# A change to a kernel

A Trainium2 kernel in Tile. Each change is traced through the code before it is run; then its result is given, and at the end why.

## The inputs

From the reference program:

~~~python
kernel_name = 'mk_decoder_preln_d2_seqx_r4_5f9f77'
~~~

The reference program's inputs, by name, type and shape:

~~~text
x: float32 [8, 112, 512]
ctx_2048: float32 [8, 375, 512]
mask_BxS2_ik0: int32 [8, 375]
mask_BxS2_bk0: bool [8, 375]
L0_attn_wq: float32 [512, 512]
L0_attn_bq: float32 [512]
L0_attn_wk: float32 [512, 512]
L0_attn_bk: float32 [512]
L0_attn_wv: float32 [512, 512]
L0_attn_bv: float32 [512]
L0_attn_wo: float32 [512, 512]
L0_attn_bo: float32 [512]
L0_xattn_Wq: float32 [512, 512]
L0_xattn_bq: float32 [512]
L0_xattn_Wk: float32 [512, 512]
L0_xattn_bk: float32 [512]
L0_xattn_Wv: float32 [512, 512]
L0_xattn_bv: float32 [512]
L0_xattn_Wo: float32 [512, 512]
L0_xattn_bo: float32 [512]
L0_xattn_ln_gamma: float32 [512]
L0_xattn_ln_beta: float32 [512]
L0_xattn_residual_scale: float32 []
L0_ffn_ln1_w: float32 [512]
L0_ffn_ln2_w: float32 [512]
L0_ffn_Wq: float32 [512, 4096]
L0_ffn_Wk: float32 [512, 512]
L0_ffn_Wv: float32 [512, 512]
L0_ffn_Wo: float32 [4096, 512]
L0_ffn_Wr: float32 [512, 32]
L0_ffn_expert_bias: float32 [32]
L0_ffn_Wg: float32 [32, 512, 256]
L0_ffn_Wu: float32 [32, 512, 256]
L0_ffn_Wd: float32 [32, 256, 512]
L0_ffn_Wsg: float32 [512, 256]
L0_ffn_Wsu: float32 [512, 256]
L0_ffn_Wsd: float32 [256, 512]
L1_attn_Wq: float32 [512, 512]
L1_attn_Wk: float32 [512, 512]
L1_attn_Wv: float32 [512, 512]
L1_attn_Wo: float32 [512, 512]
L1_attn_learnable_bias: float32 [32, 256]
L1_attn_softmax_offset: float32 [32]
L1_xattn_norm_w: float32 [512]
L1_xattn_wq: float32 [512, 512]
L1_xattn_wk: float32 [512, 512]
L1_xattn_wv: float32 [512, 512]
L1_xattn_wo: float32 [512, 512]
L1_xattn_wg: float32 [512, 512]
L1_ffn_w_gate: float32 [2048, 512]
L1_ffn_w_up: float32 [2048, 512]
L1_ffn_w_down: float32 [512, 2048]
~~~

## The kernel

This version passes the check below. Parts that the changes do not touch are left out, as marked.

~~~python
from contextlib import ExitStack, contextmanager
import numpy as np
import concourse.bass as bass
import concourse.tile as tile
from concourse import mybir
from concourse._compat import with_exitstack
from concourse.masks import make_causal_mask, make_identity
FP = mybir.dt.float32
U8 = mybir.dt.uint8
I32 = mybir.dt.int32
AF = mybir.ActivationFunctionType
ALU = mybir.AluOpType
AX = mybir.AxisListType
PSUM = bass.MemoryType.PSUM
P = 128
B, S, D = 8, 112, 512
S2 = 375
NT = B * S
NTT = NT // P
HALF = NT // 2
HB = B // 2
KC = D // P
NKC = 3
KEYS = S2 // NKC
NEXP, NI = 32, 256
NEG = -1.0e30
STRUCK = -3.0e38
@with_exitstack
def decoder(ctx: ExitStack, tc: tile.TileContext, a, out: bass.AP):
    nc = tc.nc
    V, A, G = nc.vector, nc.scalar, nc.gpsimd
    const = ctx.enter_context(tc.tile_pool(name="const", bufs=1))
    xp = ctx.enter_context(tc.tile_pool(name="xp", bufs=1))
    wp = ctx.enter_context(tc.tile_pool(name="wp", bufs=6))
    act = ctx.enter_context(tc.tile_pool(name="act", bufs=1))
    sm = ctx.enter_context(tc.tile_pool(name="sm", bufs=3))
    work = [None]
    ps = ctx.enter_context(tc.tile_pool(name="ps", bufs=2, space=PSUM))
    @contextmanager
    def phase(name):
        with tc.tile_pool(name=name, bufs=1) as stay, tc.tile_pool(name=f"{name}w", bufs=2) as w:
            work[0] = w
            yield stay
    def mm_ps():
        return ps.tile([P, 512], FP, tag="mm", name="mm")
    def sc_ps():
        return ps.tile([P, 512], FP, tag="sc", name="sc")
    def tp_ps():
        return ps.tile([P, 512], FP, tag="tp", name="tp")
    def o_ps():
        return ps.tile([P, 2, 512], FP, tag="o", name="o", bufs=1)
    x = [xp.tile([P, D], FP, tag=f"x{t}", name=f"x{t}") for t in range(NTT)]
    for t in range(NTT):
        nc.sync.dma_start(x[t], a["x"][t * P : (t + 1) * P, :])
    def load_w(src, name):
        w = wp.tile([P, 4, 512], FP, tag="w", name=name)
        nc.sync.dma_start(w, src)
        return w
    def load_row(pool, src, name):
        r = pool.tile([P, src.shape[-1]], FP, tag=name, name=name)
        nc.sync.dma_start(r, src.partition_broadcast(P))
        return r
    cols = const.tile([P, 28], FP, tag="cols", name="cols")
    nc.sync.dma_start(cols, a["cols"])
    bq0, bk0, bq1, bk1, ln1w, ln2w, normw = (cols[:, 4 * i : 4 * i + 4] for i in range(7))
    shape_consts = const.tile([P, 4 * S + P + 12], FP, tag="shape_consts", name="shape_consts")
    nc.sync.dma_start(shape_consts, a["shape_consts"])
    cos0, sin0, cos1, sin1 = (shape_consts[:, i * S : (i + 1) * S] for i in range(4))
    rot1 = shape_consts[:, 4 * S : 4 * S + P]
    mask4 = shape_consts[:, 4 * S + P : 4 * S + P + 4]
    mask8 = shape_consts[:, 4 * S + P + 4 : 4 * S + P + 12]
    ident = const.tile([P, P], FP, tag="ident", name="ident")
    make_identity(nc, ident)
    causal = const.tile([S, S], FP, tag="causal", name="causal")
    make_causal_mask(nc, causal, NEG)
    eps5 = const.tile([P, 1], FP, tag="eps5", name="eps5")
    G.memset(eps5, 1e-5)
    eps6 = const.tile([P, 1], FP, tag="eps6", name="eps6")
    G.memset(eps6, 1e-6)
    causal4 = causal.unsqueeze(1).to_broadcast([S, 4, S])
    def rsqrt(dst, src, eps, scale=1.0):
        A.activation(dst, src, AF.Sqrt, bias=eps, scale=scale)
        V.reciprocal(dst, dst)
    def row_stats(mv, src):
        st = sm.tile([P, 6], FP, tag="bn", name="bn")
        V.bn_stats(st, src)
        V.bn_aggr(mv, st)
    def layernorm_scales(src):
        mv = sm.tile([P, NTT, 2], FP, tag="mv", name="mv")
        for t in range(NTT):
            row_stats(mv[:, t, :], src[t])
        rstd = sm.tile([P, NTT], FP, tag="rstd", name="rstd")
        rsqrt(rstd, mv[:, :, 1], eps5)
        return mv, rstd
    def normed(dst, src, mv, rstd, t):
        V.tensor_scalar(dst, src, mv[:, t, 0:1], rstd[:, t : t + 1], ALU.subtract, ALU.mult)
    def transpose_tile(hT, src, t, weight=None):
        tp = tp_ps()
        for c in range(KC):
            nc.tensor.transpose(tp[:, c * P : (c + 1) * P], src[:, c * P : (c + 1) * P], ident)
        dst = hT[:, :, t * P : (t + 1) * P]
        tpv = tp.rearrange("p (c q) -> p c q", c=KC)
        if weight is None:
            A.copy(dst, tpv)
        else:
            V.tensor_tensor(dst, tpv, weight.unsqueeze(2).to_broadcast([P, KC, P]), ALU.mult)
    def layernorm_T(hT):
        mv, rstd = layernorm_scales(x)
        for t in range(NTT):
            xn = work[0].tile([P, D], FP, tag="xn", name="xn")
            normed(xn, x[t], mv, rstd, t)
            transpose_tile(hT, xn, t)
    def rmsnorm_T(hT, src, weight, eps):
        ss = sm.tile([P, NTT], FP, tag="ss", name="ss")
        for t in range(NTT):
            sq = work[0].tile([P, D], FP, tag="xn", name="sq")
            A.activation(sq, src[t], AF.Square, accum_out=ss[:, t : t + 1])
        rstd = sm.tile([P, NTT], FP, tag="rstd", name="rstd")
        rsqrt(rstd, ss, eps, scale=1.0 / D)
        for t in range(NTT):
            xn = work[0].tile([P, D], FP, tag="xn", name="xn")
            V.tensor_scalar_mul(xn, src[t], rstd[:, t : t + 1])
            transpose_tile(hT, xn, t, weight)
    def new_hT():
        return act.tile([P, KC, NT], FP, tag="hT", name="hT")
    def matmul_k(dst, lhs, rhs, n=KC):
        for k in range(n):
            nc.tensor.matmul(dst, lhs(k), rhs(k), start=(k == 0), stop=(k == n - 1))
    def project_T(hT, w, c, half):
        pp = mm_ps()
        matmul_k(
            pp[:, :HALF],
            lambda k: w[:, k, c * P : (c + 1) * P],
            lambda k: hT[:, k, half * HALF : (half + 1) * HALF],
        )
        return pp[:, :HALF]
    def project_T_all(dst, hT, w, bias=None):
        for half in range(2):
            for c in range(KC):
                pp = project_T(hT, w, c, half)
                d = dst[:, c, half * HALF : (half + 1) * HALF]
                if bias is None:
                    A.copy(d, pp)
                else:
                    A.activation(d, pp, AF.Identity, bias=bias[:, c : c + 1])
    def block_diagonal(dst, src, masks, n):
        G.tensor_tensor(
            dst,
            src.unsqueeze(1).to_broadcast([P, n, S]),
            masks.unsqueeze(2).to_broadcast([P, n, S]),
            ALU.mult,
        )
    def value_tile(rows, nh, dh, tag, chunks=1):
        va = work[0].tile([P, chunks, nh, dh + 1], FP, tag=tag, name=tag)
        G.memset(va[:rows, :, :, dh : dh + 1], 1.0)
        return va
    def softmax_exp(s, mx):
        V.tensor_tensor(s, s, mx.unsqueeze(2).to_broadcast(list(s.shape)), ALU.subtract)
        A.activation(s, s, AF.Exp)
    def transpose_probs(s, tag):
        tp = tp_ps()
        for j in range(4):
            nc.tensor.transpose(tp[:S, j * S : (j + 1) * S], s[:, j, :], ident[:S, :S])
        pT = work[0].tile([S, 4, S], FP, tag=tag, name=tag, bufs=3)
        A.copy(pT, tp[:S, : 4 * S].rearrange("p (j q) -> p j q", j=4))
        return pT
    def heads_of(po, dh, nh):
        return po[:S, :, : nh // 2 * (dh + 1)].rearrange("p g (h e) -> p g h e", e=dh + 1)
    def attention_out(oT, b, po, dh, nh, rec):
        on = work[0].tile([S, D], FP, tag="on", name="on")
# ... lines 171 to 176 left out
        tp = tp_ps()
# ... lines 178 to 182 left out
    def sums_of(po, dh, nh):
        return heads_of(po, dh, nh)[:, :, :, dh : dh + 1].rearrange("p g h e -> p g (h e)")
    def project_rows(hT, w, t, n=KC):
        pp = mm_ps()
        matmul_k(pp, lambda k: hT[:, k, t * P : (t + 1) * P], lambda k: w[:, k, :], n)
        return pp
    def self_values(hT, w, b, va, nh, dh, bias=None):
        pp = mm_ps()
        matmul_k(pp[:S, :], lambda k: hT[:, k, b * S : (b + 1) * S], lambda k: w[:, k, :])
        src = pp[:S, :].rearrange("p (h e) -> p h e", e=dh)
        if bias is None:
            V.tensor_copy(va[:S, 0, :, :dh], src)
        else:
            V.tensor_tensor(
                va[:S, 0, :, :dh], src, bias[:S, :].rearrange("p (h e) -> p h e", e=dh), ALU.add
            )
    def l0_self_attention():
        wq, wk_, wv, wo = (load_w(a[n], n) for n in ("a0_wq", "a0_wk", "a0_wv", "a0_wo"))
        with phase("a0") as p0:
# ... lines 202 to 207 left out
            qT = p0.tile([P, KC, NT], FP, tag="qT", name="qT")
            kT = p0.tile([P, KC, NT], FP, tag="kT", name="kT")
            oT = p0.tile([P, KC, NT], FP, tag="oT", name="oT")
            project_T_all(qT, hT, wq, bq0)
            project_T_all(kT, hT, wk_, bk0)
            for b in range(B):
                va = value_tile(S, 16, 32, "va")
                self_values(hT, wv, b, va, 16, 32, bv)
                kbd = work[0].tile([P, KC, 4, S], FP, tag="kbd", name="kbd")
                probs = []
                for c in range(KC):
# ... lines 219 to 224 left out
                    s = work[0].tile([S, 4, S], FP, tag="s", name="s", bufs=4)
# ... lines 226 to 229 left out
                    mx = sm.tile([S, 4], FP, tag="mx", name="mx")
# ... lines 231 to 242 left out
                rec = sm.tile([S, 16], FP, tag="rec", name="rec")
# ... lines 244 to 248 left out
    def context_keys(b, wk_, bias):
        cT = work[0].tile([P, KC, S2], FP, tag="cT", name="cT")
        nc.sync.dma_start(cT, a["ctxT"][b])
        kT = work[0].tile([P, KC, S2], FP, tag="kTx", name="kTx")
        for c in range(KC):
            pp = mm_ps()
            matmul_k(pp[:, :S2], lambda k: wk_[:, k, c * P : (c + 1) * P], lambda k: cT[:, k, :])
            if bias is None:
                A.copy(kT[:, c, :], pp[:, :S2])
            else:
                A.activation(kT[:, c, :], pp[:, :S2], AF.Identity, bias=bias[:, c : c + 1])
        return kT, cT
# ... lines 261 to 276 left out
    def context_average(po, c, pT, va):
        for j in range(4):
            h = 4 * c + j
            for kc in range(NKC):
                nc.tensor.matmul(
                    po[:S, h // 8, h % 8 * 33 : h % 8 * 33 + 33], pT[:, kc, j, :],
                    va[:KEYS, kc, h, :], start=(kc == 0), stop=(kc == NKC - 1),
                )
    def l0_cross_attention():
        wq, wk_, wv, wo = (load_w(a[n], n) for n in ("c0_wq", "c0_wk", "c0_wv", "c0_wo"))
        with phase("c0") as p0:
# ... lines 288 to 294 left out
            mi = p0.tile([KEYS, B * NKC], I32, tag="mi", name="mi")
            nc.sync.dma_start(mi, a["c0_mask"])
            mf = p0.tile([KEYS, B * NKC], FP, tag="mf", name="mf")
            V.tensor_copy(mf, mi)
            V.tensor_scalar(mf, mf, 0.5, None, ALU.is_gt)
            mbias = p0.tile([KEYS, B * NKC], FP, tag="mbias", name="mbias")
            V.tensor_scalar(mbias, mf, -1.0, 50.0, ALU.add, ALU.mult)
            mscale = p0.tile([KEYS, B * NKC], FP, tag="mscale", name="mscale")
# ... lines 303 to 307 left out
            qT = p0.tile([P, KC, NT], FP, tag="qT", name="qT")
            oT = p0.tile([P, KC, NT], FP, tag="oT", name="oT")
            project_T_all(qT, hT, wq, bq1)
            for b in range(B):
                kT, cT = context_keys(b, wk_, bk1)
                qbd = work[0].tile([P, KC, 4, S], FP, tag="kbd", name="qbd")
# ... lines 314 to 318 left out
                for c in range(KC):
                    pT = work[0].tile([KEYS, NKC, 4, S], FP, tag="pTx", name="pTx")
                    for kc in range(NKC):
                        i = b * NKC + kc
                        sc = sc_ps()
                        nc.tensor.matmul(
                            sc[:KEYS, : 4 * S], kT[:, c, kc * KEYS : (kc + 1) * KEYS],
                            qbd[:, c].rearrange("p j q -> p (j q)"), start=True, stop=True,
                        )
                        e = pT[:, kc].rearrange("p j q -> p (j q)")
                        lim = 50.0 * 32.0**0.5
                        V.tensor_scalar(e, sc[:KEYS, : 4 * S], -lim, lim, ALU.max, ALU.min)
                        A.activation(e, e, AF.Exp, bias=mbias[:, i : i + 1], scale=mscale[:, i : i + 1])
                    if pending is not None:
                        context_average(po, *pending, va)
                    pending = c, pT
                context_average(po, *pending, va)
                den = sm.tile([S, 16], FP, tag="den", name="den")
                V.tensor_scalar_mul(
                    den.rearrange("p (g h) -> p g h", g=2), sums_of(po, 32, 16), 1.0 + 1e-8
                )
                rec = sm.tile([S, 16], FP, tag="rec", name="rec")
                V.reciprocal(rec, den)
                attention_out(oT, b, po, 32, 16, rec)
            mv = sm.tile([P, NTT, 2], FP, tag="mv", name="mv")
            delta = [p0.tile([P, D], FP, tag=f"d{t}", name=f"d{t}") for t in range(NTT)]
            for t in range(NTT):
                pp = project_rows(oT, wo, t)
                V.scalar_tensor_tensor(delta[t], pp, rs, bo, ALU.mult, ALU.add)
                row_stats(mv[:, t, :], delta[t])
            rstd = sm.tile([P, NTT], FP, tag="rstd", name="rstd")
            rsqrt(rstd, mv[:, :, 1], eps5)
            for t in range(NTT):
                normed(delta[t], delta[t], mv, rstd, t)
                G.tensor_tensor(delta[t], delta[t], gamma, ALU.mult)
                V.tensor_tensor(x[t], x[t], delta[t], ALU.add)
    def l0_block():
        with tc.tile_pool(name="y", bufs=1) as yp:
            y = [yp.tile([P, D], FP, tag=f"y{t}", name=f"y{t}") for t in range(NTT)]
            mv, rstd = layernorm_scales(x)
            for t in range(NTT):
                normed(y[t], x[t], mv, rstd, t)
            l0_block_attention(y)
            l0_block_experts(y)
            for t in range(NTT):
                V.tensor_tensor(x[t], x[t], y[t], ALU.add)
    def rope_halves(dst, pp):
        src = pp.rearrange("p (b q) -> p b q", q=S)
        qc = work[0].tile([P, HB, S], FP, tag="qc", name="qc")
        V.tensor_tensor(qc, src, cos0.unsqueeze(1).to_broadcast([P, HB, S]), ALU.mult)
        qs = work[0].tile([P, HB, S], FP, tag="qs", name="qs")
        for lo, hi in ((0, 64), (64, 0)):
            V.tensor_tensor(
                qs[lo : lo + 64], src[hi : hi + 64],
                sin0[lo : lo + 64].unsqueeze(1).to_broadcast([64, HB, S]), ALU.mult,
            )
        G.tensor_tensor(dst.rearrange("p (b q) -> p b q", q=S), qc, qs, ALU.add)
    def l0_block_attention(y):
        wk_, wv = load_w(a["f0_wk"], "f0_wk"), load_w(a["f0_wv"], "f0_wv")
        with phase("f0") as p0:
            hT = new_hT()
            rmsnorm_T(hT, y, ln1w, eps5)
            kT = p0.tile([P, 4, NT], FP, tag="kT", name="kT")
            v = p0.tile([S, B, D], FP, tag="v", name="v")
# ... lines 383 to 385 left out
            for b in range(B):
                pp = mm_ps()
                matmul_k(pp[:S, :], lambda k: hT[:, k, b * S : (b + 1) * S], lambda k: wv[:, k, :])
                A.copy(v[:, b, :], pp[:S, :])
            def queries(hg):
                wq = load_w(a["f0_wq"][hg], "f0_wq")
                wo = load_w(a["f0_wo"][hg], "f0_wo")
                qT = p0.tile([P, 4, NT], FP, tag="qoT", name="qT", bufs=3)
                for half in range(2):
                    for j in range(4):
                        d = qT[:, j, half * HALF : (half + 1) * HALF]
                        rope_halves(d, project_T(hT, wq, j, half))
                return qT, wo
            def probabilities(hg, qT, b):
                sc = sc_ps()
                tok = slice(b * S, (b + 1) * S)
                for j in range(4):
                    nc.tensor.matmul(
                        sc[:S, j * S : (j + 1) * S], qT[:, j, tok], kT[:, hg // 2, tok],
                        start=True, stop=True,
                    )
                s = work[0].tile([S, 4, S], FP, tag="s", name="s", bufs=4)
                V.scalar_tensor_tensor(
                    s, sc[:S, : 4 * S].rearrange("p (j q) -> p j q", j=4),
                    128.0**-0.5, causal4, ALU.mult, ALU.add,
                )
                mx = sm.tile([S, 4], FP, tag="mx", name="mx")
                V.tensor_reduce(mx, s, AX.X, ALU.max)
                softmax_exp(s, mx)
                den = sm.tile([S, 4], FP, tag="den", name="den")
                V.tensor_reduce(den, s, AX.X, ALU.add)
                rec = sm.tile([S, 4], FP, tag="rec", name="rec")
                V.reciprocal(rec, den)
                G.tensor_tensor(s, s, rec.unsqueeze(2).to_broadcast([S, 4, S]), ALU.mult)
                return s
            def average(hg, oT, b, s):
                pT = transpose_probs(s, "pT")
                po = mm_ps()
                kv = hg // 2
                nc.tensor.matmul(
                    po[:, : 4 * S], v[:, b, kv * P : (kv + 1) * P],
                    pT.rearrange("p j q -> p (j q)"), start=True, stop=True,
                )
                A.copy(
                    oT[:, :, b * S : (b + 1) * S], po[:, : 4 * S].rearrange("p (j q) -> p j q", j=4)
                )
            for hg in range(8):
                qT, wo = queries(hg)
                oT = p0.tile([P, 4, NT], FP, tag="qoT", name="oT", bufs=3)
                waiting = []
                for b in range(B):
                    waiting.append((b, probabilities(hg, qT, b)))
                    if len(waiting) > 2:
                        average(hg, oT, *waiting.pop(0))
                for one in waiting:
                    average(hg, oT, *one)
                for t in range(NTT):
                    V.tensor_tensor(y[t], y[t], project_rows(oT, wo, t), ALU.add)
    def l0_block_experts(y):
        with phase("e0") as p0:
            wr = p0.tile([P, KC, NEXP], FP, tag="wr", name="wr", bufs=1)
            nc.sync.dma_start(wr, a["e0_wr"])
            ebias = p0.tile([P, NEXP], FP, tag="ebias", name="ebias", bufs=1)
            nc.sync.dma_start(ebias, a["e0_bias"].partition_broadcast(P))
            hT = new_hT()
            rmsnorm_T(hT, y, ln2w, eps5)
            weight = p0.tile([P, NTT, NEXP], FP, tag="weight", name="weight", bufs=1)
            for t in range(NTT):
                pp = mm_ps()
                matmul_k(pp[:, :NEXP], lambda k: hT[:, k, t * P : (t + 1) * P], lambda k: wr[:, k, :])
                sig = sm.tile([P, NEXP], FP, tag="sig", name="sig")
                A.activation(sig, pp[:, :NEXP], AF.Sigmoid)
                biased = sm.tile([P, NEXP], FP, tag="biased", name="biased")
                V.tensor_tensor(biased, sig, ebias, ALU.add)
                top = sm.tile([P, 8], FP, tag="top", name="top")
                V.max(top, biased)
                left = sm.tile([P, NEXP], FP, tag="left", name="left")
                V.match_replace(left, top, biased, STRUCK)
                w = weight[:, t, :]
                V.tensor_tensor(w, left, biased, ALU.not_equal)
                V.tensor_tensor(w, w, sig, ALU.mult)
                den = sm.tile([P, 1], FP, tag="wden", name="wden")
                V.tensor_reduce(den, w, AX.X, ALU.add)
                V.reciprocal(den, den)
                V.tensor_scalar_mul(w, w, den)
            def hidden(e):
                wgu = wp.tile([P, 2, KC, NI], FP, tag="w", name="wgu")
                nc.sync.dma_start(wgu[:, 0], a["e0_wg"][e] if e < NEXP else a["e0_wsg"])
                nc.sync.dma_start(wgu[:, 1], a["e0_wu"][e] if e < NEXP else a["e0_wsu"])
                wd = p0.tile([P, 2, D], FP, tag="wd", name="wd", bufs=4)
                nc.sync.dma_start(wd, a["e0_wd"][e] if e < NEXP else a["e0_wsd"])
                h = p0.tile([P, 2, NT], FP, tag="hid", name="hid", bufs=2)
                for ic in range(2):
                    gated(h[:, ic, :], wgu[:, 0, :, ic * P : (ic + 1) * P],
                          wgu[:, 1, :, ic * P : (ic + 1) * P], hT)
                return h, wd
            def back(e, h, wd):
                for t in range(NTT):
                    po = tp_ps()
                    matmul_k(po, lambda k: h[:, k, t * P : (t + 1) * P], lambda k: wd[:, k, :], 2)
                    if e < NEXP:
                        V.scalar_tensor_tensor(
                            y[t], po, weight[:, t, e : e + 1], y[t], ALU.mult, ALU.add
                        )
                    else:
                        V.tensor_tensor(y[t], y[t], po, ALU.add)
            pending = None
            for e in range(NEXP + 1):
                h = hidden(e)
                if pending is not None:
                    back(*pending)
                pending = e, *h
            back(*pending)
    def gated(dst, wg, wu, hT):
        for half in range(2):
            tok = slice(half * HALF, (half + 1) * HALF)
            pg, pu = mm_ps(), sc_ps()
            matmul_k(pg[:, :HALF], lambda k: wg[:, k, :], lambda k: hT[:, k, tok])
            matmul_k(pu[:, :HALF], lambda k: wu[:, k, :], lambda k: hT[:, k, tok])
            sg = work[0].tile([P, HALF], FP, tag="sg", name="sg")
            A.activation(sg, pg[:, :HALF], AF.Silu)
            V.tensor_tensor(dst[:, tok], sg, pu[:, :HALF], ALU.mult)
    def l1_self_attention():
        wq, wk_, wv, wo = (load_w(a[n], n) for n in ("a1_wq", "a1_wk", "a1_wv", "a1_wo"))
        with phase("a1") as p0:
            rows = p0.tile([S, 32, S], FP, tag="rows", name="rows")
            src = a["a1_bias"]
            nc.sync.dma_start(
                rows, bass.AP(src.tensor, src.offset, [[1, S], [2 * S - 1, 32], [1, S]])
            )
            flip = p0.tile([S, S], FP, tag="flip", name="flip")
            G.memset(flip, 0.0)
            G.affine_select(
                out=flip, in_=flip, compare_op=ALU.not_equal, fill=1.0, base=1 - S,
                pattern=[[1, S]], channel_multiplier=1,
            )
            dist = p0.tile([S, 32, S], FP, tag="dist", name="dist")
            for i in range(8):
                pp = sc_ps()
                nc.tensor.matmul(
                    pp[:S, : 4 * S], flip, rows[:, 4 * i : 4 * i + 4, :].rearrange("p h k -> p (h k)"),
                    start=True, stop=True,
                )
                V.tensor_copy(
                    dist[:, 4 * i : 4 * i + 4, :].rearrange("p h k -> p (h k)"), pp[:S, : 4 * S]
                )
            off = p0.tile([S, 32], FP, tag="off", name="off")
            nc.sync.dma_start(off, a["a1_off"].partition_broadcast(S))
            hT = new_hT()
            layernorm_T(hT)
            qT = p0.tile([P, KC, NT], FP, tag="qT", name="qT")
            kT = p0.tile([P, KC, NT], FP, tag="kT", name="kT")
            oT = p0.tile([P, KC, NT], FP, tag="oT", name="oT")
            def rope16(dst, pp):
                raw = work[0].tile([P, HALF], FP, tag="raw", name="raw")
                A.copy(raw, pp)
                pr = sc_ps()
                nc.tensor.matmul(pr[:, :HALF], rot1, raw, start=True, stop=True)
                qs = work[0].tile([P, HB, S], FP, tag="qs", name="qs")
                V.tensor_tensor(
                    qs, pr[:, :HALF].rearrange("p (b q) -> p b q", q=S),
                    sin1.unsqueeze(1).to_broadcast([P, HB, S]), ALU.mult,
                )
                qc = work[0].tile([P, HB, S], FP, tag="qc", name="qc")
                G.tensor_tensor(
                    qc, raw.rearrange("p (b q) -> p b q", q=S),
                    cos1.unsqueeze(1).to_broadcast([P, HB, S]), ALU.mult,
                )
                V.tensor_tensor(dst.rearrange("p (b q) -> p b q", q=S), qc, qs, ALU.add)
            for dst, w in ((qT, wq), (kT, wk_)):
                for half in range(2):
                    for c in range(KC):
                        rope16(dst[:, c, half * HALF : (half + 1) * HALF], project_T(hT, w, c, half))
            for b in range(B):
                tok = slice(b * S, (b + 1) * S)
                va = value_tile(S, 32, 16, "va")
                self_values(hT, wv, b, va, 32, 16)
                mxs = sm.tile([S, 32], FP, tag="mxs", name="mxs")
                po = o_ps()
                def probabilities(c, g, kbd):
                    h0 = 8 * c + 4 * g
                    sc = sc_ps()
                    nc.tensor.matmul(
                        sc[:S, : 4 * S], qT[:, c, tok],
                        kbd[:, 4 * g : 4 * g + 4, :].rearrange("p j q -> p (j q)"),
                        start=True, stop=True,
                    )
                    s = work[0].tile([S, 4, S], FP, tag="s", name="s", bufs=4)
                    V.scalar_tensor_tensor(
                        s, sc[:S, : 4 * S].rearrange("p (j q) -> p j q", j=4),
                        16.0**-0.5, dist[:, h0 : h0 + 4, :], ALU.mult, ALU.add,
                    )
                    mx = mxs[:, h0 : h0 + 4]
                    V.tensor_reduce(mx, s, AX.X, ALU.max)
                    V.tensor_tensor(mx, mx, off[:, h0 : h0 + 4], ALU.max)
                    softmax_exp(s, mx)
                    return h0, s
                def average(h0, s):
                    pT = transpose_probs(s, "pT")
                    for j in range(4):
                        h = h0 + j
                        nc.tensor.matmul(
                            po[:S, h // 16, h % 16 * 17 : h % 16 * 17 + 17], pT[:, j, :],
                            va[:S, 0, h, :], start=True, stop=True,
                        )
                waiting = []
                for c in range(KC):
                    kbd = work[0].tile([P, 8, S], FP, tag="kbd", name="kbd8")
                    block_diagonal(kbd, kT[:, c, tok], mask8, 8)
                    for g in range(2):
                        waiting.append(probabilities(c, g, kbd))
                        if len(waiting) > 2:
                            average(*waiting.pop(0))
                for one in waiting:
                    average(*one)
                den = sm.tile([S, 32], FP, tag="den", name="den")
                V.tensor_tensor(den, off, mxs, ALU.subtract)
                A.activation(den, den, AF.Exp)
                rec = sm.tile([S, 32], FP, tag="rec", name="rec")
                dv = den.rearrange("p (g h) -> p g h", g=2)
                V.tensor_tensor(dv, dv, sums_of(po, 16, 32), ALU.add)
                V.reciprocal(rec, den)
                attention_out(oT, b, po, 16, 32, rec)
            for t in range(NTT):
                V.tensor_tensor(x[t], x[t], project_rows(oT, wo, t), ALU.add)
    def l1_cross_attention():
        wg, wq, wk_, wv, wo = (load_w(a[n], n) for n in ("c1_wg", "c1_wq", "c1_wk", "c1_wv", "c1_wo"))
        with phase("c1") as p0:
            xn = [p0.tile([P, D], FP, tag=f"g{t}", name=f"xn{t}") for t in range(NTT)]
            mask = p0.tile([S, B, S2], U8, tag="mask", name="mask")
            nc.sync.dma_start(
                mask.rearrange("p b k -> p (b k)"), a["c1_mask"].partition_broadcast(S)
            )
# ... lines 619 to 626 left out
            qT = p0.tile([P, KC, NT], FP, tag="qT", name="qT")
            oT = p0.tile([P, KC, NT], FP, tag="oT", name="oT")
            project_T_all(qT, hT, wq)
            for b in range(B):
# ... lines 631 to 633 left out
                mbias = work[0].tile([S, S2], FP, tag="mbias", name="mbias")
                V.tensor_copy(mbias, mask[:, b, :])
                some = sm.tile([S, 1], FP, tag="some", name="some")
# ... lines 637 to 639 left out
                def probabilities(c):
                    s = work[0].tile([S, 4, S2], FP, tag="sx", name="sx")
# ... lines 642 to 650 left out
                    mx = sm.tile([S, 4], FP, tag="mx", name="mx")
# ... lines 652 to 654 left out
                def average(c, s):
                    pT = work[0].tile([KEYS, NKC, 4, S], FP, tag="pTx", name="pTx")
                    for kc in range(NKC):
                        tp = tp_ps()
                        for j in range(4):
                            nc.tensor.transpose(
                                tp[:KEYS, j * S : (j + 1) * S],
                                s[:, j, kc * KEYS : (kc + 1) * KEYS], ident[:S, :S],
                            )
                        A.copy(pT[:, kc], tp[:KEYS, : 4 * S].rearrange("p (j q) -> p j q", j=4))
                    context_average(po, c, pT, va)
# ... lines 666 to 672 left out
                rec = sm.tile([S, 16], FP, tag="rec", name="rec")
# ... lines 674 to 679 left out
    def l1_feed_forward():
        with phase("f1") as p0:
            hT = new_hT()
            layernorm_T(hT)
            h = p0.tile([P, 16, NT], FP, tag="hid", name="hid")
# ... lines 685 to 704 left out
def _pack(w):
    k, n = w.shape
    return w.reshape(k // P, P, n).transpose(1, 0, 2)
def _cols(v):
    return v.reshape(KC, P).T
def _rope(exponents):
    inv = np.float32(1.0) / np.power(np.float32(10000.0), exponents)
    ang = np.arange(S, dtype=np.float32)[:, None] * inv[None, :]
    return np.cos(ang).astype(np.float32).T, np.sin(ang).astype(np.float32).T
def _shape_consts():
# ... lines 715 to 717 left out
    cos1, sin1 = np.tile(c, (16, 1)), np.tile(s, (16, 1))
# ... lines 719 to 739 left out
        axis=1,
# ... lines 741 to 745 left out
    for n, src in (("wq", "Wq"), ("wk", "Wk"), ("wv", "Wv"), ("wo", "Wo")):
# ... lines 747 to 759 left out
    for n, src in (("wg", "Wg"), ("wu", "Wu"), ("wd", "Wd")):
# ... lines 761 to 769 left out
    for n, src in (("wg", "w_gate"), ("wu", "w_up")):
# ... lines 771 to 773 left out
def kernel(**inputs):
# ... lines 775 to 778 left out
    for name, v in _layout({k: np.asarray(v) for k, v in inputs.items()}).items():
# ... lines 780 to 782 left out
        aps[name] = nc.dram_tensor(f"in_{name}", v.shape, dt, kind="ExternalInput").ap()
    out = nc.dram_tensor("out_0", (NT, D), FP, kind="ExternalOutput").ap()
# ... lines 785 to 789 left out
~~~

## The check

Each version is built for the chip and then run in the instruction-level simulator with its race detector on. The run must end, and the outputs must be finite and agree with the reference within bounds. A version can fail by a data race, a semaphore race, a deadlock, NaN or inf, wrong values, a read of memory that it has not written, or a refusal by the build. The simulator fills memory that was never written with NaN and refuses most reads of bytes that still belong to an earlier tile. Tile gives a tile its slot at its first write; tiles of one tag take their slots in the order in which the code first writes them, while other ready work may be reordered; a deadlock over slots is found when the kernel is built.

## Change 1, to the kernel above

~~~diff
--- before.py
+++ after.py
@@ -6,6 +6,7 @@
 from concourse._compat import with_exitstack
 from concourse.masks import make_causal_mask, make_identity
 FP = mybir.dt.float32
+BF = mybir.dt.bfloat16
 U8 = mybir.dt.uint8
 I32 = mybir.dt.int32
 AF = mybir.ActivationFunctionType
@@ -22,7 +23,10 @@
 KC = D // P
 NKC = 3
 KEYS = S2 // NKC
-NEXP, NI = 32, 256
+NEXP, NI, TOPK = 32, 256, 8
+NBLK_MIN = NT * TOPK // P
+NBLK = (NT * TOPK - NEXP) // P + NEXP
+NWB = 4
 NEG = -1.0e30
 STRUCK = -3.0e38
 @with_exitstack
@@ -441,61 +445,253 @@
                     average(hg, oT, *one)
                 for t in range(NTT):
                     V.tensor_tensor(y[t], y[t], project_rows(oT, wo, t), ALU.add)
+    def rmsnorm_rows_T(hT, rows, src, weight, eps):
+        ss = sm.tile([P, NTT], FP, tag="ss", name="ss")
+        for t in range(NTT):
+            sq = work[0].tile([P, D], FP, tag="xn", name="sq")
+            A.activation(sq, src[t], AF.Square, accum_out=ss[:, t : t + 1])
+        rstd = sm.tile([P, NTT], FP, tag="rstd", name="rstd")
+        rsqrt(rstd, ss, eps, scale=1.0 / D)
+        for t in range(NTT):
+            xn = work[0].tile([P, D], FP, tag="xn", name="xn")
+            V.tensor_scalar_mul(xn, src[t], rstd[:, t : t + 1])
+            nc.sync.dma_start(rows[t * P : (t + 1) * P, :D], xn)
+            transpose_tile(hT, xn, t, weight)
     def l0_block_experts(y):
         with phase("e0") as p0:
-            wr = p0.tile([P, KC, NEXP], FP, tag="wr", name="wr", bufs=1)
+            hrows = tc.dram_tile([NT, D + NEXP], FP, name="hrows")
+            acc = tc.dram_tile([NT + P, D], FP, name="acc")
+            wr = p0.tile([P, KC, NEXP], FP, tag="wr", name="wr")
             nc.sync.dma_start(wr, a["e0_wr"])
-            ebias = p0.tile([P, NEXP], FP, tag="ebias", name="ebias", bufs=1)
+            ebias = p0.tile([P, NEXP], FP, tag="ebias", name="ebias")
             nc.sync.dma_start(ebias, a["e0_bias"].partition_broadcast(P))
+            wgus = wp.tile([P, 2, KC, NI], FP, tag="w", name="wgus")
+            wds = p0.tile([P, 2, D], FP, tag="wds", name="wds")
+            nc.sync.dma_start(wgus[:, 0], a["e0_wsg"])
+            nc.sync.dma_start(wgus[:, 1], a["e0_wsu"])
+            nc.sync.dma_start(wds, a["e0_wsd"])
+            def counted(name, rows, n, base, step, mult, dtype=FP):
+                c = p0.tile([rows, n], dtype, tag=name, name=name)
+                G.iota(c, pattern=[[step, n]], base=base, channel_multiplier=mult,
+                       allow_small_or_imprecise_dtypes=True)
+                return c
+            lane = counted("lane", P, P, 0, 1, 0)
+            block = counted("block", P, NBLK, 0, 1, 0)
+            expert = counted("expert", P, NEXP, 0, 1, 0)
+            thresholds = counted("thresholds", NEXP, NTT, 0, P, 0)
+            part = counted("part", P, 1, 0, 1, 1)
+            spare = counted("spare", P, 1, NT, 1, 1)
+            ones = p0.tile([P, P], BF, tag="ones", name="ones")
+            G.memset(ones, 1.0)
+            before = p0.tile([P, P], BF, tag="before", name="before")
+            G.affine_select(out=before, in_=ones, compare_op=ALU.is_gt, fill=0.0, base=0,
+                            pattern=[[1, P]], channel_multiplier=-1)
+            upto = p0.tile([NEXP, NEXP], BF, tag="upto", name="upto")
+            G.affine_select(out=upto, in_=ones[:NEXP, :NEXP], compare_op=ALU.is_ge, fill=0.0,
+                            base=0, pattern=[[1, NEXP]], channel_multiplier=-1)
+            token = p0.tile([P, NTT], FP, tag="token", name="token")
+            for t in range(NTT):
+                V.tensor_scalar(token[:, t : t + 1], part, 128.0, 2.0**t, ALU.add, ALU.mult)
+            zero = p0.tile([P, D], FP, tag="zero", name="zero")
+            G.memset(zero, 0.0)
+            for t in range(NTT + 1):
+                nc.sync.dma_start(acc[t * P : (t + 1) * P, :], zero)
             hT = new_hT()
-            rmsnorm_T(hT, y, ln2w, eps5)
-            weight = p0.tile([P, NTT, NEXP], FP, tag="weight", name="weight", bufs=1)
-            for t in range(NTT):
-                pp = mm_ps()
-                matmul_k(pp[:, :NEXP], lambda k: hT[:, k, t * P : (t + 1) * P], lambda k: wr[:, k, :])
-                sig = sm.tile([P, NEXP], FP, tag="sig", name="sig")
-                A.activation(sig, pp[:, :NEXP], AF.Sigmoid)
-                biased = sm.tile([P, NEXP], FP, tag="biased", name="biased")
-                V.tensor_tensor(biased, sig, ebias, ALU.add)
+            rmsnorm_rows_T(hT, hrows, y, ln2w, eps5)
+            lg = mm_ps()
+            for t in range(NTT):
+                matmul_k(lg[:, t * NEXP : (t + 1) * NEXP],
+                         lambda k: hT[:, k, t * P : (t + 1) * P], lambda k: wr[:, k, :])
+            def per_token(name, dtype=FP):
+                return p0.tile([P, NTT, NEXP], dtype, tag=name, name=name)
+            sig, biased, left = per_token("sig"), per_token("biased"), per_token("left")
+            A.activation(sig.rearrange("p t e -> p (t e)"), lg[:, : NTT * NEXP], AF.Sigmoid)
+            V.tensor_tensor(biased, sig, ebias.unsqueeze(1).to_broadcast([P, NTT, NEXP]), ALU.add)
+            for t in range(NTT):
                 top = sm.tile([P, 8], FP, tag="top", name="top")
-                V.max(top, biased)
-                left = sm.tile([P, NEXP], FP, tag="left", name="left")
-                V.match_replace(left, top, biased, STRUCK)
-                w = weight[:, t, :]
-                V.tensor_tensor(w, left, biased, ALU.not_equal)
-                V.tensor_tensor(w, w, sig, ALU.mult)
-                den = sm.tile([P, 1], FP, tag="wden", name="wden")
-                V.tensor_reduce(den, w, AX.X, ALU.add)
-                V.reciprocal(den, den)
-                V.tensor_scalar_mul(w, w, den)
-            def hidden(e):
-                wgu = wp.tile([P, 2, KC, NI], FP, tag="w", name="wgu")
-                nc.sync.dma_start(wgu[:, 0], a["e0_wg"][e] if e < NEXP else a["e0_wsg"])
-                nc.sync.dma_start(wgu[:, 1], a["e0_wu"][e] if e < NEXP else a["e0_wsu"])
-                wd = p0.tile([P, 2, D], FP, tag="wd", name="wd", bufs=4)
-                nc.sync.dma_start(wd, a["e0_wd"][e] if e < NEXP else a["e0_wsd"])
-                h = p0.tile([P, 2, NT], FP, tag="hid", name="hid", bufs=2)
-                for ic in range(2):
-                    gated(h[:, ic, :], wgu[:, 0, :, ic * P : (ic + 1) * P],
-                          wgu[:, 1, :, ic * P : (ic + 1) * P], hT)
-                return h, wd
-            def back(e, h, wd):
-                for t in range(NTT):
-                    po = tp_ps()
-                    matmul_k(po, lambda k: h[:, k, t * P : (t + 1) * P], lambda k: wd[:, k, :], 2)
-                    if e < NEXP:
-                        V.scalar_tensor_tensor(
-                            y[t], po, weight[:, t, e : e + 1], y[t], ALU.mult, ALU.add
-                        )
-                    else:
-                        V.tensor_tensor(y[t], y[t], po, ALU.add)
-            pending = None
-            for e in range(NEXP + 1):
-                h = hidden(e)
-                if pending is not None:
-                    back(*pending)
-                pending = e, *h
-            back(*pending)
+                V.max(top, biased[:, t, :])
+                V.match_replace(left[:, t, :], top, biased[:, t, :], STRUCK)
+            chosen = per_token("chosen", BF)
+            V.tensor_tensor(chosen, left, biased, ALU.not_equal)
+            weight = per_token("weight")
+            V.tensor_tensor(weight, chosen, sig, ALU.mult)
+            den = p0.tile([P, NTT], FP, tag="wden", name="wden")
+            V.tensor_reduce(den, weight, AX.X, ALU.add)
+            V.reciprocal(den, den)
+            V.tensor_tensor(weight, weight, den.unsqueeze(2).to_broadcast([P, NTT, NEXP]), ALU.mult)
+            nc.sync.dma_start(hrows[:, D:].rearrange("(t p) e -> p t e", p=P), weight)
+            earlier = p0.tile([P, NTT + 1, NEXP], BF, tag="earlier", name="earlier")
+            G.memset(earlier[:, 0, :], 0.0)
+            for t in range(NTT):
+                V.tensor_tensor(earlier[:, t + 1, :], earlier[:, t, :], chosen[:, t, :], ALU.add)
+            rank = mm_ps()
+            nc.tensor.matmul(rank[:, : NTT * NEXP], before, chosen.rearrange("p t e -> p (t e)"),
+                             start=True, stop=False)
+            nc.tensor.matmul(rank[:, : NTT * NEXP], ones,
+                             earlier[:, :NTT, :].rearrange("p t e -> p (t e)"),
+                             start=False, stop=True)
+            few = sc_ps()
+            nc.tensor.matmul(few[:NEXP, :1], earlier[:, NTT, :], ones[:, :1], start=True, stop=True)
+            count = sm.tile([NEXP, 1], FP, tag="count", name="count")
+            V.tensor_copy(count, few[:NEXP, :1])
+            more = sm.tile([NEXP, NTT], FP, tag="more", name="more")
+            V.tensor_scalar(more, thresholds, count, None, ALU.is_lt)
+            nblk = sm.tile([NEXP, 1], FP, tag="nblk", name="nblk")
+            V.tensor_reduce(nblk, more, AX.X, ALU.add)
+            nblks = p0.tile([NEXP, P], BF, tag="nblks", name="nblks")
+            V.tensor_copy(nblks, nblk.to_broadcast([NEXP, P]))
+            few = sc_ps()
+            nc.tensor.matmul(few[:, :NEXP], nblks, before[:NEXP, :NEXP], start=True, stop=True)
+            nc.tensor.matmul(few[:NEXP, NEXP : NEXP + 1], upto, nblks[:, :1], start=True, stop=True)
+            nc.tensor.matmul(few[:, NEXP + 1 : NEXP + 2], nblks, ones[:NEXP, :1],
+                             start=True, stop=True)
+            end = sm.tile([NEXP, 1], FP, tag="end", name="end")
+            V.tensor_copy(end, few[:NEXP, NEXP : NEXP + 1])
+            total = p0.tile([P, 1], I32, tag="total", name="total")
+            V.tensor_copy(total, few[:, NEXP + 1 : NEXP + 2])
+            first = p0.tile([P, NEXP], FP, tag="first", name="first")
+            V.tensor_scalar(first, few[:, :NEXP], float(P), 1.0, ALU.mult, ALU.add)
+            ended = p0.tile([NEXP, NBLK], BF, tag="ended", name="ended")
+            V.tensor_scalar(ended, block[:NEXP, :], end, None, ALU.is_ge)
+            few = sc_ps()
+            nc.tensor.matmul(few[:, :NBLK], ones[:NEXP, :], ended, start=True, stop=True)
+            owner = p0.tile([P, NBLK], FP, tag="owner", name="owner")
+            V.tensor_scalar_min(owner, few[:, :NBLK], float(NEXP - 1))
+            wrow = p0.tile([P, NBLK], I32, tag="wrow", name="wrow")
+            V.tensor_scalar(wrow, owner, float(P), part, ALU.mult, ALU.add)
+            same = p0.tile([P, NBLK - NWB], FP, tag="same", name="same")
+            V.tensor_tensor(same, owner[:, NWB:], owner[:, : NBLK - NWB], ALU.is_equal)
+            V.scalar_tensor_tensor(wrow[:, NWB:], same, float(NEXP * P), wrow[:, NWB:],
+                                   ALU.mult, ALU.add)
+            place = per_token("place")
+            V.tensor_tensor(
+                place, rank[:, : NTT * NEXP].rearrange("p (t e) -> p t e", t=NTT),
+                first.unsqueeze(1).to_broadcast([P, NTT, NEXP]), ALU.add,
+            )
+            V.tensor_tensor(place, place, chosen, ALU.mult)
+            places = p0.tile([P, NTT, TOPK], FP, tag="places", name="places")
+            for t in range(NTT):
+                V.max(places[:, t, :], place[:, t, :])
+            placei = p0.tile([P, NTT, TOPK], I32, tag="placei", name="placei")
+            V.tensor_scalar_add(placei, places, -1.0)
+            bits = p0.tile([P, NTT, TOPK], I32, tag="bits", name="bits")
+            low = p0.tile([P, NTT, TOPK], FP, tag="low", name="low")
+            high = p0.tile([P, NTT, TOPK], FP, tag="high", name="high")
+            V.tensor_single_scalar(bits, placei, P - 1, ALU.bitwise_and)
+            V.tensor_copy(low, bits)
+            V.tensor_single_scalar(placei, placei, 7, ALU.arith_shift_right)
+            V.tensor_copy(high, placei)
+            names = mm_ps()
+            for t in range(NTT):
+                atlow = work[0].tile([P, TOPK, P], BF, tag="atlow", name="atlow")
+                V.tensor_tensor(
+                    atlow, lane.unsqueeze(1).to_broadcast([P, TOPK, P]),
+                    low[:, t, :].unsqueeze(2).to_broadcast([P, TOPK, P]), ALU.is_equal,
+                )
+                athigh = work[0].tile([P, TOPK, NBLK], BF, tag="athigh", name="athigh")
+                V.tensor_tensor(
+                    athigh, block.unsqueeze(1).to_broadcast([P, TOPK, NBLK]),
+                    high[:, t, :].unsqueeze(2).to_broadcast([P, TOPK, NBLK]), ALU.is_equal,
+                )
+                A.mul(athigh, athigh, token[:, t : t + 1])
+                for k in range(TOPK):
+                    nc.tensor.matmul(
+                        names[:, :NBLK], atlow[:, k, :], athigh[:, k, :],
+                        start=(t == 0 and k == 0), stop=(t == NTT - 1 and k == TOPK - 1),
+                    )
+            name = p0.tile([P, NBLK], FP, tag="name", name="name")
+            V.tensor_copy(name, names[:, :NBLK])
+            upper = p0.tile([P, NBLK], I32, tag="upper", name="upper")
+            V.tensor_single_scalar(upper, name.bitcast(I32), 16, ALU.logical_shift_right)
+            tok = p0.tile([P, NBLK], FP, tag="tok", name="tok")
+            V.tensor_scalar(tok, upper, -134.0 * 128.0, None, ALU.add)
+            row_in = p0.tile([P, NBLK], I32, tag="row_in", name="row_in")
+            V.tensor_scalar_max(row_in, tok, 0.0)
+            free = p0.tile([P, NBLK], FP, tag="free", name="free")
+            V.tensor_scalar(free, tok, 0.0, spare, ALU.is_lt, ALU.mult)
+            row_out = p0.tile([P, NBLK], I32, tag="row_out", name="row_out")
+            V.scalar_tensor_tensor(row_out, tok, 0.0, free, ALU.max, ALU.add)
+            hs = p0.tile([P, 2, NT], FP, tag="hid", name="hid")
+            for ic in range(2):
+                gated(hs[:, ic, :], wgus[:, 0, :, ic * P : (ic + 1) * P],
+                      wgus[:, 1, :, ic * P : (ic + 1) * P], hT)
+            for t in range(NTT):
+                po = tp_ps()
+                matmul_k(po, lambda k: hs[:, k, t * P : (t + 1) * P], lambda k: wds[:, k, :], 2)
+                V.tensor_tensor(y[t], y[t], po, ALU.add)
+            wbuf = [(wp.tile([P, 2, KC, NI], FP, tag="w", name=f"wgu{i}"),
+                     p0.tile([P, 2, D], FP, tag=f"wd{i}", name=f"wd{i}")) for i in range(NWB)]
+            tables = [a[n].rearrange("e p k n -> (e p) (k n)") for n in ("e0_wg", "e0_wu", "e0_wd")]
+            outs = o_ps()
+            loaded = {}
+            def gather(dst, table, index, bound=None):
+                G.indirect_dma_start(
+                    dst, None, table, bass.IndirectOffsetOnAxis(ap=index, axis=0),
+                    bounds_check=bound, oob_is_err=False,
+                )
+            def load(i):
+                wgu, wd = wbuf[i % NWB]
+                h = work[0].tile([P, D + NEXP], FP, tag="hrow", name="hrow", bufs=3)
+                gather(h, hrows, row_in[:, i : i + 1])
+                index = wrow[:, i : i + 1]
+                for dst, table in zip((wgu[:, 0], wgu[:, 1], wd), tables):
+                    gather(dst.rearrange("p k n -> p (k n)"), table, index, NEXP * P - 1)
+                loaded[i] = h
+            def hidden(i):
+                h = loaded.pop(i)
+                wgu, wd = wbuf[i % NWB]
+                tp = tp_ps()
+                for c in range(KC):
+                    nc.tensor.transpose(tp[:, c * P : (c + 1) * P], h[:, c * P : (c + 1) * P], ident)
+                hbT = work[0].tile([P, KC, P], FP, tag="hbT", name="hbT")
+                V.tensor_tensor(
+                    hbT, tp.rearrange("p (c q) -> p c q", c=KC),
+                    ln2w.unsqueeze(2).to_broadcast([P, KC, P]), ALU.mult,
+                )
+                pick = sm.tile([P, NEXP], FP, tag="pick", name="pick")
+                V.scalar_tensor_tensor(pick, expert, owner[:, i : i + 1], h[:, D:],
+                                       ALU.is_equal, ALU.mult)
+                w = sm.tile([P, 1], FP, tag="pw", name="pw")
+                V.tensor_reduce(w, pick, AX.X, ALU.add)
+                gu = mm_ps()
+                matmul_k(gu, lambda k: hbT[:, k, :], lambda k: wgu[:, :, k, :])
+                sg = work[0].tile([P, NI], FP, tag="sgb", name="sgb")
+                A.activation(sg, gu[:, :NI], AF.Silu)
+                hid = work[0].tile([P, NI], FP, tag="hidb", name="hidb")
+                V.tensor_tensor(hid, sg, gu[:, NI:], ALU.mult)
+                return i, hid, w
+            def back(i, hid, w):
+                wd = wbuf[i % NWB][1]
+                tp = sc_ps()
+                for c in range(2):
+                    nc.tensor.transpose(tp[:, c * P : (c + 1) * P], hid[:, c * P : (c + 1) * P], ident)
+                hidT = work[0].tile([P, 2, P], FP, tag="hidT", name="hidT")
+                A.copy(hidT, tp[:, : 2 * P].rearrange("p (c q) -> p c q", c=2))
+                po = outs[:, i % 2, :]
+                matmul_k(po, lambda k: hidT[:, k, :], lambda k: wd[:, k, :], 2)
+                o = work[0].tile([P, D], FP, tag="ob", name="ob", bufs=3)
+                A.mul(o, po, w)
+                G.indirect_dma_start(
+                    acc, bass.IndirectOffsetOnAxis(ap=row_out[:, i : i + 1], axis=0), o, None,
+                    compute_op=ALU.add,
+                )
+            def run(lo, hi):
+                pending = None
+                for i in range(lo, hi):
+                    if i + 2 < NBLK:
+                        load(i + 2)
+                    now = hidden(i)
+                    if pending is not None:
+                        back(*pending)
+                    pending = now
+                back(*pending)
+            load(0)
+            load(1)
+            run(0, NBLK)
+            for t in range(NTT):
+                s = work[0].tile([P, D], FP, tag="xn", name="sum")
+                nc.sync.dma_start(s, acc[t * P : (t + 1) * P, :])
+                V.tensor_tensor(y[t], y[t], s, ALU.add)
     def gated(dst, wg, wu, hT):
         for half in range(2):
             tok = slice(half * HALF, (half + 1) * HALF)
~~~

### Trace

1. Hunks in order.
- Constants: `BF`, `TOPK = 8`, `NBLK_MIN`, `NBLK`, `NWB = 4`.
- `rmsnorm_rows_T`: the old norm plus a DMA of `xn` to DRAM `hrows` columns 0..511.
- `l0_block_experts`, first part: DRAM tiles `hrows` [896, 544] and `acc` [1024, 512]; iotas, bf16 masks, zero fill, routing for all seven token tiles in `lg` (mm tag).
- Middle part: ranks, block counts, `owner`, `wrow`, slot names in `names` (mm), `row_in`, `row_out`.
- Shared expert through `gated`; tags `hid`, `wds`, wp `w`.
- Block loop: four weight buffers, gathers on GpSimd, `outs` (o tag, two banks), scatter-add to `acc`; then `y` += `acc`.
- Removed: the dense 33-expert loop and its `wd`, `hid` rings.

2. Constants. NT·TOPK = 7168, `NBLK_MIN` = 56 and is unused. `NBLK` = 7136 // 128 + 32 = 55 + 32 = 87. With nonzero counts c, sum ceil(c/128) is at most floor((7168-32)/128) + 32 = 87, and an empty expert only lowers it. So every block index is at most 86.

3. Masks. `before` keeps j - p > 0, so before[p, j] = 1 for j > p; `upto` is 1 for j >= p. The rank product sums chosen[k] over k < p, and the second matmul adds `earlier[:, t]`, which holds tiles 0..t-1. `earlier[:, 0, :]` is memset and entry t+1 is written by the loop, up to 7, exact in bf16. Both operands of each such matmul are bf16, and the sum lands in fp32 PSUM.

4. Does a second start in `few` destroy an earlier result in that bank? Three single matmuls write columns 0..31, 32 and 33. By the Trainium skill's PSUM page a starting matmul clears written-bits over the bank, not data. Each group is one matmul, so no later addition depends on those bits. `lg` runs its seven groups one after another, each closed before the next starts, on disjoint columns. The data survive.

5. Block counts. `more` is 128·t < count for t = 0..6: count 0 gives 0, 128 gives 1, 129 gives 2, 896 gives 7. `few[:, :NEXP]` is the exclusive prefix, `end` the inclusive one. `ended` is block >= end[e], and its column sum is the owning expert; blocks past the total give 32, cut to 31 by `tensor_scalar_min`. `first` = 128·prefix + 1, so a chosen `place` is at least 1 and an unchosen one 0. `V.max` of 32 entries returns exactly the eight chosen, and subtracting 1.0 gives the slot.

6. Slot to token. low = slot & 127, high = slot >> 7, both on int32. `atlow` [P, 8, 128] and `athigh` [P, 8, 87] scaled by `token` = (p + 128)·2^t. Values 128..255 have eight significant bits, exact in bf16. Each (lane, block) receives at most one nonzero term over 7·8 = 56 matmuls, first with start, last with stop. The fp32 word shifted right by 16 is (134 + t)·128 + p; subtracting 134·128 leaves 128t + p. For t = 6, p = 127: 18047 - 17152 = 895. Correct. An empty slot gives -17152: `row_in` 0, `row_out` = 0 + spare = 896 + p, at most 1023, inside `acc`.

7. Is `names` held too long in its tag? mm order is `lg`, `rank`, `names`, then `gated`. With two slots, `names` waits for `lg`, whose last reader is the sigmoid; `pg` waits for `rank`, whose reader is `place`. Both readers come earlier and need nothing later. No cycle arises.

8. Weight skipping. `wrow` = 128·owner + part, plus 4096 when owner[i] equals owner[i-4]. A raised index is at least 4096, above the bound 4095, and with `oob_is_err=False` nothing is written. Could the buffer hold another expert? Owners never decrease, so equality at i-4 and i makes i-3..i-1 equal too, and buffer i % 4 was last used by i-4. Blocks 0..3 have no offset, since only `wrow[:, NWB:]` is changed, so all four buffers are fully written before the first skip. Tail blocks owned by 31 follow the same rule.

9. Weight ring. Iteration i issues `load(i + 2)` into buffer (i+2) % 4 = (i-2) % 4. `back(i-2)` was emitted in iteration i-1, so its reads precede this write in the code and Tile orders it as a write after reads. First trips: load 0, 1, then 2 at i = 0, 3 at i = 1, 4 at i = 2 after `back(0)`. At i = 84 load 86 is the last. The wp tag needs `wgus` plus four of six slots; earlier weights are released by readers already emitted.

10. Other rings. `hrow` has three: blocks i, i+1, i+2, and load(i+3) comes after `hidden(i)`. `hidb` has two: hid(i) lives until `back(i)` in iteration i+1, and `hidden(i+2)` follows it. `pw` has three. `outs` alternates banks by i % 2; the matmul of block i+2 waits for `A.mul` of block i on that bank. PSUM is 2+2+2+2 = 8 banks.

11. Space. The e0 pool loses wd 16 KiB and hid 14 KiB and gains wds 4, wd0..3 16, hid 7, zero 2 and about 10 of small tiles; hrow, ob, atlow, hbT and the rest add near 30 to the work pool. With x, y, wp and hT at about 90 KiB, the sum is around 185 KiB against about 208. A margin of some 20 KiB remains.

12. Who writes `hrows` before the gathers? Columns 0..511 for all seven tiles by `rmsnorm_rows_T`, columns 512..543 by the `weight` DMA over all 896 rows. Gathered rows are 0..895, so no byte is unwritten. Values there lack ln2w, and `hbT` multiplies by `ln2w` after the transpose, as the dense path did.

13. Scatter-add. Can two additions collide? Within one block an expert's tokens are distinct and empty lanes go to distinct rows 896 + p. Across blocks a token recurs, and the Trainium skill's DMA page says an accumulate beside another access of the same bytes loses writes unless its semaphore is waited for. Each scatter names the whole tile `acc`, so successive ones overlap as writes of one tracked tile, and Tile puts the wait between them. Eight zero DMAs cover all 1024 rows first, and the final loads read `acc` after the last scatter by the same tracking.

14. Operand legality. GpSimd gets only SBUF and DRAM: iota, memset, affine_select, indirect DMA. VectorE instructions take at most one PSUM tensor. Accumulating DMA is issued from GpSimd, where that page places it. `gu` takes `wgu[:, :, k, :]`, 2 × 256 = 512 columns into one bank. `total` is written and unused, which harms nothing. The layout of the `e0_w*` tables is left out; the old `[e]` slices show [32, 128, k, n].

15. Shared expert. `hT` feeds `gated` before any change of `hT`; `y` is updated after `rmsnorm_rows_T` read it. The pick by `owner` selects the normalised weight. Empty lanes compute finite values sent to spare rows that are never read back into `y`.

16. Weighing. No fault follows from the printed lines. The riskiest access is the repeated scatter-add into `acc`, closed by `acc` being one tracked tile in every scattering `G.indirect_dma_start`; next is the skipped reload, closed by `same` over a distance of `NWB`. The forecast is a pass, with some doubt over the builder's handling of the new indirect forms.

Verdict before the run: it passes the check (chance of passing: 82 in 100).

### Result

The version passed the check.

## Why change 1 passed

A near version was refused by the build:

~~~text
ValueError: Not enough space for pool "e0w" with 36.625 kb per partition, max_allocated=0 in MemoryType.SB. There was 30.28125 kb per partition left
  Pool allocated at kernel.py:45
  line 983, in kernel: decoder(tc, aps, out)
~~~

From that version to this one:

~~~diff
--- before.py
+++ after.py
@@ -466,9 +466,8 @@
             ebias = p0.tile([P, NEXP], FP, tag="ebias", name="ebias")
             nc.sync.dma_start(ebias, a["e0_bias"].partition_broadcast(P))
-            wgs, wus, wds = (p0.tile([P, KC, NI], FP, tag="wgs", name="wgs"),
-                             p0.tile([P, KC, NI], FP, tag="wus", name="wus"),
-                             p0.tile([P, 2, D], FP, tag="wds", name="wds"))
-            nc.sync.dma_start(wgs, a["e0_wsg"])
-            nc.sync.dma_start(wus, a["e0_wsu"])
+            wgus = wp.tile([P, 2, KC, NI], FP, tag="w", name="wgus")
+            wds = p0.tile([P, 2, D], FP, tag="wds", name="wds")
+            nc.sync.dma_start(wgus[:, 0], a["e0_wsg"])
+            nc.sync.dma_start(wgus[:, 1], a["e0_wsu"])
             nc.sync.dma_start(wds, a["e0_wsd"])
             def counted(name, rows, n, base, step, mult, dtype=FP):
@@ -615,11 +614,11 @@
             hs = p0.tile([P, 2, NT], FP, tag="hid", name="hid")
             for ic in range(2):
-                gated(hs[:, ic, :], wgs[:, :, ic * P : (ic + 1) * P],
-                      wus[:, :, ic * P : (ic + 1) * P], hT)
+                gated(hs[:, ic, :], wgus[:, 0, :, ic * P : (ic + 1) * P],
+                      wgus[:, 1, :, ic * P : (ic + 1) * P], hT)
             for t in range(NTT):
                 po = tp_ps()
                 matmul_k(po, lambda k: hs[:, k, t * P : (t + 1) * P], lambda k: wds[:, k, :], 2)
                 V.tensor_tensor(y[t], y[t], po, ALU.add)
-            wbuf = [(p0.tile([P, 2, KC, NI], FP, tag=f"wgu{i}", name=f"wgu{i}"),
+            wbuf = [(wp.tile([P, 2, KC, NI], FP, tag="w", name=f"wgu{i}"),
                      p0.tile([P, 2, D], FP, tag=f"wd{i}", name=f"wd{i}")) for i in range(NWB)]
             tables = [a[n].rearrange("e p k n -> (e p) (k n)") for n in ("e0_wg", "e0_wu", "e0_wd")]
~~~

SBUF space is where a near version of this change broke. The near version put `wgs`, `wus` and four `wgu{i}` tiles in `p0`: 4 + 4 + 4 × 8 = 40 KiB per partition. Its message says pool "e0w" needed 36.625 KiB with 30.28125 left, so it was 6.34375 KiB short.

The passing lines are `wgus = wp.tile([P, 2, KC, NI], FP, tag="w", name="wgus")` and `wbuf = [(wp.tile(...)`. They use tag `w`, whose six 8 KiB slots `wp` (`bufs=6`) holds already, so they cost nothing new and five of six are taken. With "e0w" unchanged, 40 - 6.34375 = 33.65625 KiB stays free. Either move alone would have sufficed: 8 or 32 KiB.

The rule, that a pool must fit in what is left when it is allocated, comes from the message. The borrowed slots are safe because earlier holders of tag `w` have had their readers emitted, and because `load(i + 2)` refills a buffer only after `back(i - 2)` was emitted. The skip through `same` compares blocks `NWB` apart, the reuse distance of `wbuf`.

The trace in hindsight. The forecast was right. Step 9 decided it: five of six `wp` slots, with the reload after `back(i-2)`. Step 11 reached the right side with a false number: "A margin of some 20 KiB remains". From the message it is 40 - (36.625 - 30.28125) = 33.65625 KiB. Against the step's own "about 208", the sum is then near 174 KiB, so "around 185 KiB" was too high as well. Its "near 30" for the added work tiles holds: 36.625 less `xn` 4 and `sg` 3.5 is 29.125.

Step 16 ranked the scatter-add as the riskiest access; the near version shows that space is where a close variant did fail. Step 13 rested on a guess, that Tile treats each scatter as touching all of `acc`; the run shows only that no race between the scatters was reported in the simulator, and the chip was not run. Step 14 read the table layout from the old `[e]` slices, since the packing lines are left out; the passing outputs bear it out.

To carry over. When a change adds long-lived buffers to a phase, add up the pools in bytes and see which tiles borrow slots of a ring already allocated; then count the ring's live holders and check that each slot's earlier readers come first.
